# A change to a kernel

A Trainium2 kernel in raw Bass. Each change is traced through the code before it is run; then its result is given, and at the end why.

## The inputs

From the reference program:

~~~python
kernel_name = 'mk_seq_postln_d1_jaxref_r8_6734e9'
~~~

The reference program's inputs, by name, type and shape:

~~~text
L0_attn_x: float32 [8, 256, 128]
L0_attn_Wq: float32 [128, 128]
L0_attn_bq: float32 [128]
L0_attn_Wk: float32 [128, 8]
L0_attn_bk: float32 [8]
L0_attn_Wv: float32 [128, 8]
L0_attn_bv: float32 [8]
L0_attn_Wo: float32 [128, 128]
L0_attn_bo: float32 [128]
L0_ffn_g1: float32 [128]
L0_ffn_g2: float32 [128]
L0_ffn_wq: float32 [128, 1024]
L0_ffn_wk: float32 [128, 256]
L0_ffn_wv: float32 [128, 256]
L0_ffn_wo: float32 [1024, 128]
L0_ffn_router_w: float32 [128, 8]
L0_ffn_router_b: float32 [8]
L0_ffn_w1: float32 [8, 128, 256]
L0_ffn_w2: float32 [8, 128, 256]
L0_ffn_w3: float32 [8, 256, 128]
~~~

## The kernel

This version passes the check below. Parts that the changes do not touch are left out, as marked.

~~~python
from contextlib import ExitStack
import numpy as np
import concourse.bass as bass
from concourse import mybir
F32 = mybir.dt.float32
F32R = mybir.dt.float32r
BF16 = mybir.dt.bfloat16
ALU = mybir.AluOpType
ACT = mybir.ActivationFunctionType
AX = mybir.AxisListType
P = 128
NB, T, C = 8, 256, 128
NT = T // P
NTILES = NB * NT
H = 16
DA = C // H
DB = 64
HKV = 4
G = H // HKV
E, HID = 8, 256
# ... lines 21 to 27 stand in the diff
ROWS = P * 4 * E
assert P * sum(COUNT) < ROWS
GROUPS = [(i, list(range(START[i] + k, START[i] + min(k + 2, COUNT[i])))) for i in range(2) for k in range(0, COUNT[i], 2)]
# ... lines 31 to 38 stand in the diff
BLOCKS = {DIAG0: (0, 0), OFF: (0, 1), DIAG1: (1, 1)}
CHUNKS = [(DIAG0, 0), (DIAG0, 1), (OFF, 0), (DIAG1, 0), (OFF, 1), (DIAG1, 1)]
KINDS_A = [DIAG0, OFF, DIAG1]
CHUNKS_A = [(kind, half) for kind in KINDS_A for half in range(2)]
NCH = len(CHUNKS)
ORDER = [("TA", "tv0"), ("TA", "tv1"), ("MA", "am0"), ("MA", "am1"), ("MB", "bm0"), ("MB", "bm1"),
# ... lines 45 to 51 left out
         ("PA", "qkv"), ("TB", "xfT"), ("SA", "av0"), ("PB", "r00"), ("PB", "r01"), ("PB", "r02"), ("TB", "lg"),
         ("PB", "r10"), ("PB", "r11"), ("PB", "r12"), ("SA", "av1"),
# ... lines 54 to 61 stand in the diff
    def __init__(self, banks):
        self.banks, self.at = banks, {}
# ... lines 64 to 76 stand in the diff
    def bank(self, step, name):
        return self.at[step, name] % self.banks
    def full(self, step, name):
        return self.at[step, name] + 1
    def freed(self, step, name):
        return self.at[step, name] // self.banks
RING = Ring(4)
# ... lines 84 to 101 left out
    before = np.tile(np.tri(E, k=-1, dtype=np.float32).reshape(1, -1), (P, 1))
# ... lines 103 to 124 left out
NROW = 3 * DA
HA = H + 1
HK = HID // P
RG = P // 4
# ... lines 129 to 133 left out
def build(nc, x, Wq, bq, Wk, bk, Wv, bv, Wo, bo, g1, g2, wq, wk, wv, wo, router_w, router_b,
          w1, w2, w3, cf, cb, out):
    with ExitStack() as ctx:
        inv_dram = nc.dram_tensor("inv_dram", (2 * H, P), F32, kind="Internal").ap()
        xs_dram = nc.dram_tensor("xs_dram", (ROWS + NB * T, C), F32, kind="Internal").ap()
        ys_dram = [nc.dram_tensor(f"ys_dram{i}", (P * n + 1, C), F32, kind="Internal").ap()
                   for i, n in enumerate(COUNT)]
        def rows(dram, lo, hi):
            return dram[P * lo:P * hi, :].rearrange("(t p) c -> p t c", p=P)
# ... lines 143 to 146 left out
        def sem(name):
            return ctx.enter_context(nc.semaphore(name))
        ps_st = psum("ps_st", [P, 2, 2, 512])
        ps_r = psum("ps_r", [P, RING.banks, 512])
# ... lines 151 to 161 left out
        before = cft[:, CF_BEFORE:CF_BEFORE + E * E].rearrange("p (e f) -> p e f", e=E)
# ... lines 163 to 180 left out
        z_all = x1_all
        xf_all = x_all
# ... lines 183 to 225 left out
        xe = [flat_q[:, 0:COUNT[0] * C].rearrange("p (t c) -> p t c", c=C),
              flat1[:, 0:COUNT[1] * C].rearrange("p (t c) -> p t c", c=C)]
        ysb = flat_q[:, COUNT[0] * C:COUNT[0] * C + 4 * C].rearrange("p (a t c) -> p a t c", a=2, c=C)
        xgT = [xT_a, xT_b]
# ... lines 230 to 241 left out
        xf = sb("xf", [P, NT, C])
        xfT = sb("xfT", [P, T])
# ... lines 244 to 254 left out
        fstat = late[:, 5 * NTILES * E:5 * NTILES * E + 6 * NTILES].rearrange("p (t x) -> p t x", t=NTILES)
# ... lines 256 to 259 left out
        gidx = sb("gidx", [P, NTILES], mybir.dt.uint32)
# ... lines 261 to 265 left out
        held, first, last = (late[:, 1096 + E * i:1096 + E * (i + 1)] for i in range(3))
# ... lines 267 to 270 left out
        fmv = late[:, 1140:1140 + 2 * NTILES].rearrange("p (t k) -> p t k", k=2)
        froot = late[:, 1172:1172 + 3 * NTILES].rearrange("p (k t) -> p k t", k=3)
        carrier = sb("carrier", [P, 1])
        map_in, share_in, keep_in = sem("map_in"), sem("share_in"), sem("keep_in")
        ch_in = sem("ch_in")
        oh_in, e_in, chain_r = sem("oh_in"), sem("e_in"), sem("chain_r")
        up_full = sem("up_full")
# ... lines 278 to 287 stand in the diff
        first_bias, late_bias = sem("first_bias"), sem("late_bias")
        wb_in = sem("wb_in")
# ... lines 290 to 295 left out
        free = [sem(f"free{b}") for b in range(RING.banks)]
# ... lines 297 to 319 left out
        z_in = sem("z_in")
        xf_in = sem("xf_in")
        xfa_in = sem("xfa_in")
        out_dma = sem("out_dma")
        def pt_b(kind):
            return pt[:, kind % 2]
        def pt_a(kind):
# ... lines 327 to 337 stand in the diff
            eng.wait_ge(full, RING.full(s, name))
            return RING.bank(s, name)
        block = ctx.enter_context(nc.Block())
        @block.sync
        def _(sp):
# ... lines 343 to 346 left out
            sp.wait_ge(prep, 1)
# ... lines 348 to 360 left out
            sp.wait_ge(wb_in, WB_IN)
            sp.wait_ge(zx_in, 1)
            nc.sync.dma_start(xs_dram[0:ROWS, :].rearrange("(e p j) c -> p e (j c)", e=E, p=P),
                              zeros.unsqueeze(1).broadcast_to([P, E, 4 * C])).then_inc(z_dma, 16)
            for i in range(2):
                nc.sync.dma_start(ys_dram[i][P * COUNT[i]:, :], zeros[0:1, 0:C]).then_inc(z_dma, 16)
            def divisors(s):
                sp.wait_ge(inv_sb, s)
# ... lines 369 to 375 left out
            def row_of_max_a(s, t):
                emptied(sp, s, f"nm{t}")
                rows = qta[NROW::RG, :, P * t:P * (t + 1)]
                nc.sync.dma_start(rows.bitcast(F32), nega[t][:, :].bitcast(F32)).then_inc(r_dma[t], 16)
            for s in range(FIRST, NB):
                on = stages(s)
                if s + AHEAD["TA"] == NB:
                    sp.wait_ge(x1_in, NB)
# ... lines 384 to 396 left out
                if "MB" in on:
                    emptied(sp, s, "nmT")
                    for t in range(NT):
                        nc.sync.dma_start(nrow[0:1, :, P * t:P * (t + 1)],
# ... lines 401 to 409 stand in the diff
                    .then_inc(ys_dma[n % 2], 16)
            for i, (lo, hi) in enumerate(FINAL):
                sp.wait_ge(fin_in, i + 1)
                nc.sync.dma_start(out.rearrange("b (t p) c -> p (b t) c", p=P)[:, lo:hi, :],
                                  z_all[:, lo:hi, :]).then_inc(out_dma, 16)
            sp.wait_ge(out_dma, 16 * len(FINAL))
        @block.gpsimd
        def _(pool):
# ... lines 418 to 426 left out
            for u in range(2):
                ins = nc.gpsimd.memset(va[u][:, :, DA:DA + 1], 1.0)
            ins.then_inc(prep, 1)
            def spread_a(n):
# ... lines 431 to 441 left out
                nc.gpsimd.tensor_tensor(places[:, :, :, DA:2 * DA], one, hi_k, ALU.subtract).then_inc(kz_in, 1)
            def add_rotary(s, t):
                for i in range(3):
                    emptied(pool, s, f"p{t}{i}")
                    w = 512 if i < 2 else HKV * DB
                    part = qkr[:, t, 512 * i:512 * i + w]
                    nc.gpsimd.tensor_tensor(part, part, prod[:, (3 * t + i) % 2, 0:w], ALU.add).then_inc(add_in, 1)
            def scatter(i, lo, hi, src):
# ... lines 450 to 465 stand in the diff
                    pool.wait_ge(b_dma, 32 * s)
                    for k in range(HKV // 2):
                        ins = nc.gpsimd.tensor_tensor(
                            oT[:, k], pvb[1 - u][:, k, :, :].rearrange("p t (g c) -> p t g c", g=G), oT[:, k], ALU.mult)
                    ins.then_inc(oT_in, 1)
# ... lines 471 to 475 left out
                if s == FIRST:
                    for z in range(2):
                        nc.gpsimd.memset(kdiag[z][:, :, :, :].bitcast(F32), 0.0).then_inc(zeroed, 1)
                    nc.gpsimd.memset(zeros, 0.0).then_inc(zx_in, 1)
# ... lines 480 to 482 left out
                if "PB" in on:
                    pool.wait_ge(add_in, 6 * (s + 2) + 6)
                    if "SB" in on:
# ... lines 486 to 520 stand in the diff
            def fill(s, name):
                assert next(order) == (s, name)
                b, f = RING.bank(s, name), RING.freed(s, name)
                if f > 0:
                    pe.wait_ge(free[b], f)
                return ps_r[:, b, :]
# ... lines 527 to 547 left out
            def scores_a(s, c):
# ... lines 549 to 559 left out
                for a in range(4):
                    rows = slice(RG * a, RG * a + NROW + 1)
# ... lines 562 to 640 left out
            def project_out(s):
                for t in range(NT):
                    o = fill(s, f"bo{t}")
                    if t == 0:
                        pe.wait_ge(oT_in, 1 + s)
                    for j in range(H // 2):
                        mm = nc.tensor.matmul(o[:, 0:C], oT[:, j % 2, t, j // 2, :], wob[:, j, :],
                                              start=j == 0, stop=j == H // 2 - 1)
                    mm.then_inc(full, 1)
            def turn_tokens(s):
                o = fill(s, "xfT")
                pe.wait_ge(xf_in, s)
                for t in range(NT):
                    mm = nc.tensor.transpose(o[:, P * t:P * (t + 1)], xf[:, t, :], ident)
                mm.then_inc(full, 1)
            def logits(s):
                o = fill(s, "lg")
                emptied(pe, s, "xfT")
                for t in range(NT):
                    nc.tensor.matmul(o[:, E * t:E * (t + 1)], xfT[:, P * t:P * (t + 1)], rw[:, :],
                                     start=True, stop=False)
                    mm = nc.tensor.matmul(o[:, E * t:E * (t + 1)], ones3[:, :], rb3, start=False, stop=True)
                mm.then_inc(full, 1)
# ... lines 664 to 670 stand in the diff
                    first = max(lo, i + 1)
                    mm = nc.tensor.matmul(o[:, :, first - lo:, :], cbt[:, CB_ONES:CB_ONES + P],
                                          oh_b[:, :, i, :].unsqueeze(2).broadcast_to([P, 2, hi - first, E]),
                                          start=False, stop=i == hi - 2, skip_group_check=True)
                mm.then_inc(full, 1)
# ... lines 676 to 682 stand in the diff
                for k in range(lo, hi):
# ... lines 684 to 699 left out
            def scores(s, pair):
# ... lines 701 to 705 left out
                for c, o in zip(chunks, banks):
                    kind, half = CHUNKS[c]
# ... lines 708 to 716 left out
                for c, o in zip(chunks, banks):
                    kind, half = CHUNKS[c]
                    kt, qt = BLOCKS[kind]
                    kk, qq = slice(P * kt, P * (kt + 1)), slice(P * qt, P * (qt + 1))
                    for kl, ql in ((False, False), (True, False), (False, True)):
                        for b in range(2):
                            rows = slice(DB * b, DB * (b + 1))
# ... lines 724 to 787 left out
            def step(s):
# ... lines 789 to 808 left out
                    turn_out(s)
# ... lines 810 to 816 stand in the diff
                    project_out_a(s)
# ... lines 818 to 824 stand in the diff
                maxima(s, 4, 6)
# ... lines 826 to 832 left out
                if "TB" in on:
                    project_out(s)
                maxima_a(s, 8, 10)
                maxima(s, 6, 8)
# ... lines 837 to 842 stand in the diff
                    values(s, 3)
# ... lines 844 to 855 left out
                if "MB" in on:
# ... lines 857 to 863 stand in the diff
                    scores_a(s, 1)
                if "PB" in on:
# ... lines 866 to 872 stand in the diff
                if "SA" in on:
# ... lines 874 to 881 stand in the diff
                        pe.wait_ge(xe_in[i][k], 16)
                o = fill(NB, f"xg{n}")
                for t, tile in enumerate(g):
                    mm = nc.tensor.transpose(o[:, P * t:P * (t + 1)], xe[i][:, tile - START[i], :], ident)
                mm.then_inc(full, 1)
            expert = {}
            def find_experts(n):
                tiles = [tile for _, g in GROUPS[n:n + 2] for tile in g]
                if tiles:
                    pe.wait_ge(map_in, GROUPS[min(n + 1, NG - 1)][0] + 1)
                    _, at = nc.values_load_multi_w_load_instructions(
# ... lines 893 to 898 stand in the diff
                    pe.wait_ge(prod_e, n - 1)
                for t, tile in enumerate(g):
                    mm = nc.tensor.matmul(ps_st[:, n % 2, t, :], xgT[n % 2][:, P * t:P * (t + 1)],
                                          w12_flat[:, bass.ds(expert[tile] * 2, 2 * HID)], start=True, stop=True)
# ... lines 903 to 910 left out
            def down(n, g):
                emptied(pe, NB, f"ht{n}")
                o = fill(NB, f"dn{n}")
                for t, tile in enumerate(g):
                    at = expert.pop(tile)
                    for k in range(HK):
                        mm = nc.tensor.matmul(o[:, C * t:C * (t + 1)], hidT[:, n % 2, t, k, :],
# ... lines 918 to 939 stand in the diff
                    find_experts(n + 1)
# ... lines 941 to 952 left out
        def _(dve):
            def newton(root, chain, at):
                nc.vector.tensor_tensor(root.a[:, :], root.r0[:, :], root.r0[:, :], ALU.mult).then_inc(chain, 1)
                dve.wait_ge(chain, at + 1)
                nc.vector.tensor_tensor(root.a[:, :], root.a[:, :], root.v[:, :], ALU.mult).then_inc(chain, 1)
                dve.wait_ge(chain, at + 2)
                nc.vector.tensor_scalar(root.a[:, :], root.a[:, :], -0.5, 1.5, ALU.mult, ALU.add).then_inc(chain, 1)
                dve.wait_ge(chain, at + 3)
                nc.vector.tensor_tensor(root.r[:, :], root.r0[:, :], root.a[:, :], ALU.mult).then_inc(chain, 1)
                dve.wait_ge(chain, at + 4)
            def mean_square(src, root, chain, at, var):
                for t in range(NT):
                    nc.vector.tensor_tensor_reduce(junk[:, t, :], src[:, t, :], src[:, t, :], 1.0, 0.0, ALU.mult,
                                                   ALU.add, root.ss[:, t:t + 1]).then_inc(chain, 1)
                dve.wait_ge(chain, at + 2)
# ... lines 968 to 1059 left out
            def rotate(s, t):
                n = s + AHEAD["PB"]
                for i in range(3):
                    b = filled(dve, s, f"p{t}{i}")
                    at = 6 * n + (3 * t + i)
# ... lines 1065 to 1069 left out
                    half = DB // 2
# ... lines 1071 to 1074 left out
                    src, m2 = ps_r[:, b, 0:w], prod[:, (3 * t + i) % 2, 0:w]
# ... lines 1076 to 1080 left out
                    nc.vector.tensor_tensor(heads(m2, half, DB), heads(src, 0, half), tab(1, half, DB),
                                            ALU.mult).then_inc(free[b], 1)
            def split(s, t):
                u, n = s % 2, s + AHEAD["PB"]
                for i in range(3):
# ... lines 1086 to 1088 left out
                    src = ps_r[:, b, :].rearrange("p (j t) -> p j t", j=4)
                    if i < 2:
                        ins = nc.vector.tensor_tensor(qlo[u][:, 4 * i:4 * i + 4, cols], src,
                                                      qhi[u][:, 4 * i:4 * i + 4, cols].bitcast(F32), ALU.subtract)
                    else:
                        for k in range(2):
                            half = slice(DB * k, DB * (k + 1))
                            ins = nc.vector.tensor_tensor(klo[u][half, :, cols], src[half, 0:2],
                                                          kdiag[u][half, :, k, cols].bitcast(F32), ALU.subtract)
                    ins.then_inc(free[b], 1)
# ... lines 1099 to 1101 left out
            def step(s):
# ... lines 1103 to 1106 left out
                if "TB" in on:
                    invert(s)
                if "TA" in on:
# ... lines 1110 to 1121 stand in the diff
                maxima(s, 2, 4)
                if "TA" in on:
                    layernorm_a(s)
                if "PB" in on:
                    x1 = x1_all[:, NT * n:NT * (n + 1), :]
                    mean_square(x1, root_p, chain_p, CHAIN_B * n, var_p)
                maxima_a(s, 4, 6)
                maxima(s, 4, 6)
                if "PB" in on:
                    dve.wait_ge(r0_p, n + 1)
                    newton(root_p, chain_p, CHAIN_B * n + 2)
                    for t in range(NT):
                        ins = nc.vector.scalar_tensor_tensor(xn[:, t, :], x1[:, t, :], root_p.r[:, t:t + 1],
                                                             g1b[:, :], ALU.mult, ALU.mult)
                    ins.then_inc(xn_in, 1)
# ... lines 1137 to 1145 left out
                if "TB" in on:
                    dve.wait_ge(r0_t, m + 1)
                    newton(root_t, chain_t, CHAIN_B * m + 2)
                    if m:
                        dve.wait_ge(xfa_in, m)
                    for t in range(NT):
                        ins = nc.vector.scalar_tensor_tensor(xf[:, t, :], y[:, t, :], root_t.r[:, t:t + 1],
                                                             g2b[:, :], ALU.mult, ALU.mult)
                    ins.then_inc(xf_in, 1)
# ... lines 1155 to 1160 left out
                if "PB" in on:
                    split(s, 0)
# ... lines 1163 to 1169 stand in the diff
            at = [0]
            def link(ins):
                at[0] += 1
                ins.then_inc(chain_r, 1)
                dve.wait_ge(chain_r, at[0])
            TT, V = nc.vector.tensor_tensor, nc.vector
            def invert_weights(s, t):
                turned = vb[0][:, :, :, :].rearrange("p t k d -> p (t k d)")
                for k in range(HKV // 2):
                    b = filled(dve, s, f"ws{t}{k}")
                    V.transpose(turned, ps_r[:, b, :]).then_inc(free[b], 1)
# ... lines 1181 to 1184 left out
            def divide_values(s, t):
# ... lines 1186 to 1188 left out
                for k in range(HKV // 2):
                    ins = TT(oT[:, k, t], pvb[s % 2][:, k, t, :].rearrange("p (g c) -> p g c", g=G),
# ... lines 1191 to 1193 left out
                else:
                    ins.then_inc(oT_in, 1)
            def residual(s, m):
                for t in range(NT):
                    b = filled(dve, s, f"bo{t}")
                    TT(y[:, t, :], ps_r[:, b, 0:C], x1_all[:, NT * m + t, :], ALU.add).then_inc(free[b], 1)
                for t in range(NT):
                    emptied(dve, s, f"bo{t}")
                TT(z_all[:, NT * m:NT * (m + 1), :], x1_all[:, NT * m:NT * (m + 1), :], y[:, :, :], ALU.add) \
                    .then_inc(z_in, 1)
            def take_logits(s, m):
                b = filled(dve, s, "lg")
                V.tensor_copy(lg_all[:, NT * m:NT * (m + 1), :],
                              ps_r[:, b, 0:NT * E].rearrange("p (t e) -> p t e", t=NT)).then_inc(free[b], 1)
            def first_choices(part):
# ... lines 1209 to 1215 stand in the diff
                    link(TT(rt[:, 0, here], src, top[:, k, here].unsqueeze(2).broadcast_to([P, n, E]), ALU.is_equal))
                    link(TT(rt[:, 0, here], rt[:, 0, here], down.unsqueeze(1).broadcast_to([P, n, E]), ALU.mult))
                    link(V.tensor_reduce(ru[:, 0, here], rt[:, 0, here], AX.X, ALU.max))
                    link(TT(oh[:, k, here], rt[:, 0, here], ru[:, 0, here].unsqueeze(2).broadcast_to([P, n, E]),
                            ALU.is_equal))
                    if k == 0:
                        link(V.scalar_tensor_tensor(rt[:, 1, here], oh[:, 0, here], -3e38, lg_all[:, here, :],
                                                    ALU.mult, ALU.add))
                        src = rt[:, 1, here]
                link(V.tensor_copy(oh_b[:, :, here, :], oh[:, :, here, :]))
                TT(ru[:, 1, here], top[:, 1, here], top[:, 0, here], ALU.subtract).then_inc(oh_in, 1)
            def admit(part):
# ... lines 1228 to 1234 stand in the diff
                link(TT(rv[:, here], rt[:, 0, here], rt[:, 1, here], ALU.add))
                for k, seen in enumerate((rt[:, 0, here], rv[:, here])):
                    link(V.scalar_tensor_tensor(oh[:, k, here], seen, float(CAP), oh[:, k, here], ALU.is_lt, ALU.mult))
# ... lines 1238 to 1243 left out
            def shares(lo, hi, count):
                here = slice(lo, hi)
                dve.wait_ge(e_in, count)
                link(V.tensor_scalar(ru[:, 3, here], ru[:, 2, here], 1.0, None, ALU.add))
                link(V.reciprocal(score[:, 0, here], ru[:, 3, here]))
                link(TT(score[:, 1, here], ru[:, 2, here], score[:, 0, here], ALU.mult))
                link(V.tensor_reduce(fits[:, :, here], oh[:, :, here], AX.X, ALU.add))
                link(TT(fits[:, :, here], fits[:, :, here], score[:, :, here], ALU.mult))
                link(TT(score[:, :, here], score[:, :, here], fits[:, :, here], ALU.subtract))
                link(TT(wy[:, here], fits[:, 0, here], fits[:, 1, here], ALU.add))
                TT(wx[:, here], score[:, 0, here], score[:, 1, here], ALU.add).then_inc(share_in, 1)
            def slots(i):
                lo, hi = PASSES[i]
# ... lines 1257 to 1263 stand in the diff
                link(V.tensor_reduce(held, over[:, :, :], AX.X, ALU.add))
                link(TT(pref[:, :, :], held.unsqueeze(1).broadcast_to([P, E, E]), before, ALU.mult))
                link(V.tensor_reduce(first, pref[:, :, :], AX.X, ALU.add))
# ... lines 1267 to 1273 stand in the diff
                V.scalar_tensor_tensor(sidx[:, here], slot[:, 0, here], -1.0, slot[:, 1, here], ALU.add, ALU.add) \
                    .then_inc(sc_in, 1)
                link(TT(last, first, held, ALU.add))
                e3 = ended[:, 0:count * E].rearrange("p (t e) -> p t e", e=E)
                link(TT(e3, places[:, 0:count].unsqueeze(2).broadcast_to([P, count, E]),
                        last.unsqueeze(1).broadcast_to([P, count, E]), ALU.is_ge))
                link(V.tensor_reduce(ahead[:, 0:count], e3, AX.X, ALU.add))
                V.tensor_scalar(tmap[:, START[i]:START[i] + count], ahead[:, 0:count], float(E - 1), float(HID),
                                ALU.min, ALU.mult).then_inc(map_in, 1)
                dve.wait_ge(sc_in, i + 1)
                link(V.tensor_scalar(slot[:, 1, here], slot[:, 0, here], 0.0, float(P * sum(COUNT[:i + 1]) + 1),
                                     ALU.is_equal, ALU.mult))
                link(V.scalar_tensor_tensor(gidx[:, here], slot[:, 0, here], float(-1 - P * START[i]), slot[:, 1, here], ALU.add, ALU.add))
# ... lines 1287 to 1304 left out
            def take_hidden(n, g):
                b = filled(dve, NB, f"ht{n}")
                w = len(g) * HID
                V.tensor_copy(hidT[:, n % 2].rearrange("p t k c -> p (t k c)")[:, 0:w], ps_r[:, b, 0:w]) \
                    .then_inc(free[b], 1)
            def take_outputs(n, g):
# ... lines 1311 to 1313 left out
                V.tensor_copy(ysb[:, n % 2, 0:len(g), :], ps_r[:, b, 0:len(g) * C].rearrange("p (t c) -> p t c", c=C)) \
                    .then_inc(free[b], 1)
            def add_kept(lo, hi, count):
                dve.wait_ge(keep_in, count)
                for k in range(lo, hi):
                    kept = xf[:, k - (NTILES - NT), :] if k >= NTILES - NT else xf_all[:, k, :]
                    ins = TT(z_all[:, k, :], z_all[:, k, :], kept, ALU.add)
                link(ins)
# ... lines 1322 to 1352 stand in the diff
                    for t in range(NT):
                        ins = V.scalar_tensor_tensor(xf[:, t, :], y[:, t, :], root_t.r[:, t:t + 1], g2b[:, :],
                                                     ALU.mult, ALU.mult)
                    ins.then_inc(xf_in, 1)
# ... lines 1357 to 1359 left out
                if (n, half) == (4, 0):
                    admit(1)
                if (n, half) == (5, 0):
# ... lines 1363 to 1377 stand in the diff
                between(n, 0)
                if n > 0:
                    take_hidden(n - 1, GROUPS[n - 1][1])
                if n > 1:
                    take_outputs(n - 2, GROUPS[n - 2][1])
                between(n, 1)
# ... lines 1384 to 1393 stand in the diff
            act.wait_ge(prep, 1)
            for b, lo in ((bq, 0), (bk, C), (bv, C + DA)):
# ... lines 1396 to 1401 left out
            def exp_a(s, c):
                n = s + AHEAD["SA"]
                kind, half = CHUNKS_A[c]
# ... lines 1405 to 1408 left out
            def exp(s, c):
                if "SB" in stages(s):
                    kind, half = CHUNKS[c]
# ... lines 1412 to 1415 left out
            def neg_max(s):
# ... lines 1417 to 1419 left out
                nc.scalar.activation(negmax[:, :], ps_r[0:NT * H, b, 0:P], ACT.Copy, scale=-1.0) \
                    .then_inc(free[b], 1)
# ... lines 1422 to 1448 left out
            def take_values(s, i):
                if "SB" in stages(s):
# ... lines 1451 to 1453 left out
                    nc.scalar.activation(pvb[s % 2][:, i % 2, i // 2, :], ps_r[:, b, :], ACT.Copy).then_inc(free[b], 1)
            def take_weights(s, qt):
                if "SB" in stages(s) and s < NB - 1:
# ... lines 1457 to 1459 left out
                    nc.scalar.activation(smb[:, qt, :], ps_r[:, b, :], ACT.Copy).then_inc(free[b], 1)
            def high_parts(s, t):
                u = s % 2
                for i in range(3):
                    b = filled(act, s, f"r{t}{i}")
                    src = ps_r[:, b, :].rearrange("p (j t) -> p j t", j=4)
                    cols = slice(P * t, P * (t + 1))
                    if i < 2:
                        ins = nc.scalar.activation(qhi[u][:, 4 * i:4 * i + 4, cols], src, ACT.Copy)
                    else:
                        for k in range(2):
                            half = slice(DB * k, DB * (k + 1))
                            ins = nc.scalar.activation(kdiag[u][half, :, k, cols], src[half, 0:2], ACT.Copy)
                    ins.then_inc(hi_in, 1)
            def turned_tokens(s):
                b = filled(act, s, "xfT")
                nc.scalar.activation(xfT[:, :], ps_r[:, b, 0:T], ACT.Copy).then_inc(free[b], 1)
            def step(s):
                on, n, m = stages(s), s + AHEAD["PB"], s - 1
                if n == 0:
                    act.wait_ge(zeroed, 6)
                if s == 0:
# ... lines 1482 to 1488 stand in the diff
                take_values(s, 0)
                if "TA" in on:
# ... lines 1491 to 1500 left out
                if "PB" in on:
                    turned_x(s, "bx", xT_b)
# ... lines 1503 to 1508 stand in the diff
                if "PA" in on:
                    turned_x(s, "ax", xT_a)
                if "SA" in on:
                    exp_a(s, 0)
# ... lines 1513 to 1519 stand in the diff
                    exp_a(s, 2)
                    exp_a(s, 3)
# ... lines 1522 to 1531 left out
                    turned_a(s, "qT", qta)
                    turned_a(s, "kT", kta)
# ... lines 1534 to 1539 stand in the diff
                act.wait_ge(up_full, n + 1)
                if n > 1:
# ... lines 1542 to 1551 stand in the diff
                    filled(act, NB, f"ht{n - 2}")
# ... lines 1553 to 1565 stand in the diff
                    weigh(*PASSES[1], 2)
                    nc.scalar.preload_act_table_set("gelu_and_others")
# ... lines 1568 to 1584 left out
~~~

## The check

Each version is built for the chip and then run in the instruction-level simulator with its race detector on. The run must end, and the outputs must be finite and agree with the reference within bounds. A version can fail by a data race, a semaphore race, a deadlock, NaN or inf, wrong values, a read of memory that it has not written, or a refusal by the build. The simulator fills memory that was never written with NaN and refuses most reads of bytes that still belong to an earlier tile.

## Change 1, to the kernel above

~~~diff
--- before.py
+++ after.py
@@ -21,7 +21,8 @@
 CAP = NB * T // E
 EPS_LN, EPS_RMS = 1e-5, 1e-6
 NEG = -1e30
-PASSES = [(0, NTILES - 2 * NT), (NTILES - 2 * NT, NTILES)]
+NB0 = NB - 3
+PASSES = [(0, NB0 * NT), (NB0 * NT, NTILES)]
 PARTS = PASSES
 COUNT = [hi - lo + E - 1 for lo, hi in PASSES]
 START = [0, COUNT[0]]
@@ -31,8 +32,8 @@
 NG = len(GROUPS)
 NG0 = (COUNT[0] + 1) // 2
 CHUNKS_X = [[(START[i] + k, START[i] + min(k + 4, COUNT[i])) for k in range(0, COUNT[i], 4)] for i in range(2)]
-GATHERS = [(0, 6), (6, 12), (12, 16)]
-FINAL = PASSES
+GATHERS = [(0, 5), (5, 10), (10, 13), (13, 16)]
+FINAL = [(0, 10), (10, 13), (13, 16)]
 QA = DA * (H + 1)
 QB = (H + HKV) * DB
 DIAG0, OFF, DIAG1 = 0, 1, 2
@@ -54,8 +55,12 @@
          ("PA", "qT0"), ("PA", "qT1"), ("PA", "kT0"), ("PA", "kT1")]
 AHEAD = {"PA": 4, "MA": 3, "SA": 3, "TA": 2, "PB": 2, "MB": 1, "SB": 0, "TB": -1}
 FIRST = -AHEAD["PA"]
-AT_LAST = {"bv0": ["bv0", "cnt0"], "sm0": ["ws00", "ws01", "rk0"], "bv3": [], "sm1": ["ws10", "ws11", "bv3"]}
-BETWEEN = {(0, 1): ["bo0", "bo1"], (2, 1): ["xfT"], (3, 0): ["lg"], (4, 0): ["cnt1"], (5, 0): ["rk1"]}
+ROUTED = [NB - 2, NB]
+IN_STEP = {NB - 2: {"bv0": [(NB - 2, "bv0"), (NB - 2, "cnt0")], "sm0": [(NB - 2, "sm0"), (NB - 2, "rk0")]},
+           NB - 1: {"sm0": [(NB - 1, "ws00"), (NB - 1, "ws01")], "bv3": [], "xfT": [], "lg": [],
+                    "sm1": [(NB, "xg0"), (NB - 1, "ws10"), (NB - 1, "ws11"), (NB - 1, "bv3")]}}
+BETWEEN = {(0, 0): [(NB - 1, "xfT")], (0, 1): [(NB, "bo0"), (NB, "bo1")], (1, 0): [(NB - 1, "lg")],
+           (2, 0): [(NB, "xfT")], (3, 0): [(NB, "lg")], (4, 0): [(NB, "cnt1")], (5, 0): [(NB, "rk1")]}
 def stages(step):
     return {x for x, a in AHEAD.items() if 0 <= step + a < NB}
 class Ring:
@@ -64,13 +69,12 @@
         for step in range(FIRST, NB):
             for stage, name in ORDER:
                 if stage in stages(step):
-                    for n in AT_LAST.get(name, [name]) if step == NB - 1 else [name]:
-                        self.add(step, n)
-        self.add(NB, "xg0")
+                    for at, n in IN_STEP.get(step, {}).get(name, [(step, name)]):
+                        self.add(at, n)
         for n in range(NG + 1):
-            for name in BETWEEN.get((n, 0), []) + [f"ht{n - 1}"] * (n > 0) + [f"xg{n + 1}"] * (n + 1 < NG) \
-                    + [f"dn{n - 2}"] * (n > 1) + BETWEEN.get((n, 1), []):
-                self.add(NB, name)
+            for at, name in BETWEEN.get((n, 0), []) + [(NB, f"ht{n - 1}")] * (n > 0) \
+                    + [(NB, f"xg{n + 1}")] * (n + 1 < NG) + [(NB, f"dn{n - 2}")] * (n > 1) + BETWEEN.get((n, 1), []):
+                self.add(at, name)
         self.add(NB, f"dn{NG - 1}")
     def add(self, step, name):
         self.at[step, name] = len(self.at)
@@ -278,10 +282,12 @@
         a_in = sem("a_in")
         prod_e = sem("prod_e")
         hid_in = sem("hid_in")
-        zx_in, z_dma, sc_in, sc_dma = sem("zx_in"), sem("z_dma"), sem("sc_in"), sem("sc_dma")
+        zx_in, z_dma, sc_in = sem("zx_in"), sem("z_dma"), sem("sc_in")
+        sc_dma = [sem("sc_dma0"), sem("sc_dma1")]
         xe_in = [[sem(f"xe_in{i}{k}") for k in range(len(CHUNKS_X[i]))] for i in range(2)]
         ys_dma = [sem("ys_dma0"), sem("ys_dma1")]
-        yg_in = [sem(f"yg_in{i}") for i in range(len(GATHERS))]
+        yg_even_odd = [sem("yg_even"), sem("yg_odd")]
+        yg_last = [sem("yg_last0"), sem("yg_last1")]
         chain_f, fin_in = sem("chain_f"), sem("fin_in")
         inv_sb = sem("inv_sb")
         id_in, w_in, c_in, bias_in = sem("id_in"), sem("w_in"), sem("c_in"), sem("bias_in")
@@ -327,11 +333,11 @@
             return pt[:, 2 + kind % 2]
         def counted(part):
             lo, hi = PARTS[part]
-            return ps_r[:, RING.bank(NB - (part == 0), f"cnt{part}"), 0:2 * (hi - lo) * E] \
+            return ps_r[:, RING.bank(ROUTED[part], f"cnt{part}"), 0:2 * (hi - lo) * E] \
                 .rearrange("p (k t e) -> p k t e", k=2, t=hi - lo)
         def ranked(i):
             lo, hi = PASSES[i]
-            return ps_r[:, RING.bank(NB - 1 + i, f"rk{i}"), 0:(hi - lo + 1) * E].rearrange("p (t e) -> p t e", e=E)
+            return ps_r[:, RING.bank(ROUTED[i], f"rk{i}"), 0:(hi - lo + 1) * E].rearrange("p (t e) -> p t e", e=E)
         def emptied(eng, s, name):
             eng.wait_ge(free[RING.bank(s, name)], RING.freed(s, name) + 1)
         def filled(eng, s, name):
@@ -401,9 +407,6 @@
                                           negmax[H * t:H * (t + 1), :]).then_inc(n_dma, 16)
             sp.wait_ge(oT_in, 1 + NB - 1)
             nc.sync.dma_start(w3s, w3.rearrange("e (k p) c -> p e k c", p=P)).then_inc(w3_in, 16)
-            sp.wait_ge(sc_dma, 16 * (PASSES[0][1] - PASSES[0][0]))
-            for k, (lo, hi) in enumerate(CHUNKS_X[0]):
-                nc.sync.dma_start(xe[0][:, lo:hi, :], rows(xs_dram, lo, hi)).then_inc(xe_in[0][k], 16)
             for n, (i, g) in enumerate(GROUPS):
                 emptied(sp, NB, f"dn{n}")
                 nc.sync.dma_start(rows(ys_dram[i], g[0] - START[i], g[-1] + 1 - START[i]), ysb[:, n % 2, 0:len(g), :]) \
@@ -450,16 +453,24 @@
                 pool.wait_ge(sc_in, i + 1)
                 pool.wait_ge(z_dma, 48)
                 for k in range(lo, hi):
+                    if k > 1:
+                        pool.wait_ge(sc_dma[k % 2], 16 * (k // 2))
                     nc.gpsimd.indirect_dma_start(xs_dram[:, :], bass.IndirectOffsetOnAxis(sidx[:, k:k + 1], 0),
-                                                 src[:, k - lo, :], None).then_inc(sc_dma, 16)
+                                                 src[:, k - lo, :], None).then_inc(sc_dma[k % 2], 16)
+            def load_slots(i):
+                for a in range(2):
+                    pool.wait_ge(sc_dma[a], 8 * PASSES[i][1])
+                for k, (lo, hi) in enumerate(CHUNKS_X[i]):
+                    nc.gpsimd.dma_start(xe[i][:, lo - START[i]:hi - START[i], :], rows(xs_dram, lo, hi)) \
+                        .then_inc(xe_in[i][k], 16)
             def keep_inputs(lo, hi, src):
                 for k in range(lo, hi):
                     ins = nc.gpsimd.tensor_tensor(src[:, k - lo, :], src[:, k - lo, :],
                                                   wx[:, k:k + 1].broadcast_to([P, C]), ALU.mult)
                 ins.then_inc(keep_in, 1)
-            def gather(k, i, f):
+            def gather(k, i, landed):
                 nc.gpsimd.indirect_dma_start(yg[i][:, k - PASSES[i][0], :], None, ys_dram[i][:, :],
-                                             bass.IndirectOffsetOnAxis(gidx[:, k:k + 1], 0)).then_inc(yg_in[f], 16)
+                                             bass.IndirectOffsetOnAxis(gidx[:, k:k + 1], 0)).then_inc(landed, 16)
             for s in range(FIRST, NB):
                 on, u, m = stages(s), s % 2, s - 1
                 if "TB" in on:
@@ -486,35 +497,36 @@
                         pool.wait_ge(full, RING.full(s, "sm1"))
                     nc.gpsimd.tensor_copy(vb[u][:, :, :, :].rearrange("p t k d -> p t (k d)"), qkr[:, :, QB:]) \
                         .then_inc(v_in, 1)
+                if s == ROUTED[0]:
+                    pool.wait_ge(xfa_in, NB0)
+                    scatter(0, *PASSES[0], xf_all)
+                    load_slots(0)
                 if s == NB - 1:
-                    pool.wait_ge(xfa_in, NB - 2)
-                    scatter(0, *PASSES[0], xf_all)
+                    pool.wait_ge(share_in, 1)
+                    keep_inputs(*PASSES[0], xf_all)
                 if "TB" in on:
                     pool.wait_ge(xf_in, m + 1)
                     nc.gpsimd.tensor_copy(xf_all[:, NT * m:NT * (m + 1), :], xf[:, :, :]).then_inc(xfa_in, 1)
-            lo, hi = PASSES[0]
-            pool.wait_ge(sc_dma, 16 * (hi - lo))
-            pool.wait_ge(share_in, 1)
-            keep_inputs(lo, hi, xf_all)
+            lo, hi = PASSES[1]
             pool.wait_ge(xfa_in, NB - 1)
             pool.wait_ge(xf_in, NB)
-            scatter(1, NTILES - 2 * NT, NTILES - NT, xf_all[:, NTILES - 2 * NT:, :])
-            scatter(1, NTILES - NT, NTILES, xf)
-            pool.wait_ge(sc_dma, 16 * NTILES)
-            for k, (lo, hi) in enumerate(CHUNKS_X[1]):
-                nc.gpsimd.dma_start(xe[1][:, lo - START[1]:hi - START[1], :], rows(xs_dram, lo, hi)) \
-                    .then_inc(xe_in[1][k], 16)
+            scatter(1, lo, hi - NT, xf_all[:, lo:, :])
+            scatter(1, hi - NT, hi, xf)
+            load_slots(1)
             pool.wait_ge(share_in, 2)
-            keep_inputs(NTILES - 2 * NT, NTILES - NT, xf_all[:, NTILES - 2 * NT:, :])
-            keep_inputs(NTILES - NT, NTILES, xf)
+            keep_inputs(lo, hi - NT, xf_all[:, lo:, :])
+            keep_inputs(hi - NT, hi, xf)
             for a in range(2):
                 pool.wait_ge(ys_dma[a], 16 * ((NG0 + 1 - a) // 2))
             for k in range(*PASSES[0]):
-                gather(k, 0, k // 6)
+                if k > 1:
+                    pool.wait_ge(yg_even_odd[k % 2], 16 * (k // 2))
+                gather(k, 0, yg_even_odd[k % 2])
             for a in range(2):
                 pool.wait_ge(ys_dma[a], 16 * ((NG + 1 - a) // 2))
-            for k in range(*PASSES[1]):
-                gather(k, 1, 2)
+            for part in range(2):
+                for k in range(*GATHERS[2 + part]):
+                    gather(k, 1, yg_last[part])
         @block.tensor
         def _(pe):
             order = iter(RING.at)
@@ -664,7 +676,7 @@
             def counts(part):
                 lo, hi = PARTS[part]
                 pe.wait_ge(oh_in, part + 1)
-                fill(NB - (part == 0), f"cnt{part}")
+                fill(ROUTED[part], f"cnt{part}")
                 o = counted(part)
                 nc.tensor.matmul(o, tri, oh_b[:, :, lo:hi, :], start=True, stop=False, skip_group_check=True)
                 for i in range(hi - 1):
@@ -676,7 +688,7 @@
             def ranks(i):
                 lo, hi = PASSES[i]
                 pe.wait_ge(ch_in, i + 1)
-                fill(NB - 1 + i, f"rk{i}")
+                fill(ROUTED[i], f"rk{i}")
                 o = ranked(i)
                 nc.tensor.matmul(o[:, 0:hi - lo, :], tri, chosen[:, lo:hi, :], start=True, stop=False,
                                  skip_group_check=True)
@@ -810,7 +822,7 @@
                 if "SB" in on:
                     pe.wait_ge(v_in, s + 1)
                 values(s, 0)
-                if s == NB - 1:
+                if s == ROUTED[0]:
                     counts(0)
                 maxima_a(s, 2, 4)
                 if "TA" in on:
@@ -818,7 +830,7 @@
                 maxima(s, 2, 4)
                 values(s, 1)
                 weights(s, 0)
-                if s == NB - 1:
+                if s == ROUTED[0]:
                     ranks(0)
                 scores(s, 1)
                 maxima_a(s, 4, 6)
@@ -837,6 +849,8 @@
                 if "PB" in on:
                     project(s, 0)
                 if s == NB - 1:
+                    turn_slots(0, *GROUPS[0])
+                    find_experts(0)
                     weights(s, 1)
                     values(s, 3)
                 else:
@@ -857,7 +871,7 @@
                     max_rows(s)
                 if "PA" in on:
                     project_a(s)
-                if "TB" in on:
+                if "TB" in on and s < NB - 1:
                     turn_tokens(s)
                 if "SA" in on:
                     values_a(s, 0)
@@ -866,7 +880,7 @@
                     turn_qk(s, 0)
                 if "SA" in on:
                     scores_a(s, 2)
-                if "TB" in on:
+                if "TB" in on and s < NB - 1:
                     logits(s)
                 if "PB" in on:
                     turn_qk(s, 1)
@@ -874,8 +888,6 @@
                     values_a(s, 1)
                 if "PA" in on:
                     turn_qk_a(s)
-            for s in range(FIRST, NB):
-                step(s)
             def turn_slots(n, i, g):
                 for k, (lo, hi) in enumerate(CHUNKS_X[i]):
                     if lo <= g[0] < hi:
@@ -893,6 +905,8 @@
                         tmap[0:1, tiles[0]:tiles[-1] + 1], engines=[mybir.EngineType.PE],
                         min_val=0, max_val=(E - 1) * HID)
                     expert.update(zip(tiles, at))
+            for s in range(FIRST, NB):
+                step(s)
             def up(n, i, g):
                 emptied(pe, NB, f"xg{n}")
                 if n > 1:
@@ -918,22 +932,20 @@
                                               w3_flat[:, bass.ds(at + C * k, C)], start=k == 0, stop=k == HK - 1)
                 mm.then_inc(full, 1)
             def between(n, half):
-                for name in BETWEEN.get((n, half), []):
+                for at, name in BETWEEN.get((n, half), []):
                     if name == "cnt1":
                         counts(1)
                     if name == "rk1":
                         ranks(1)
                     if name == "bo0":
-                        project_out(NB)
+                        project_out(at)
                     if name == "xfT":
-                        turn_tokens(NB)
+                        turn_tokens(at)
                     if name == "lg":
-                        logits(NB)
+                        logits(at)
             pe.wait_ge(w12_in, 32)
             pe.wait_ge(w3_in, 16)
             pe.wait_ge(probs_b, NB * E_B)
-            turn_slots(0, *GROUPS[0])
-            find_experts(0)
             for n, (i, g) in enumerate(GROUPS):
                 up(n, i, g)
                 if n % 2:
@@ -1110,12 +1122,13 @@
                     normalise_a(s)
                 maxima_a(s, 0, 2)
                 maxima(s, 0, 2)
-                if s == NB - 1:
+                if s == ROUTED[0]:
                     first_choices(0)
                     admit(0)
                     slots(0)
+                    shares(*PASSES[0], 1)
+                if s == NB - 1:
                     invert_weights(s, 0)
-                    shares(*PASSES[0], 1)
                 maxima_a(s, 2, 4)
                 if "TA" in on:
                     residual_a(s)
@@ -1163,7 +1176,7 @@
                 if s == NB - 1:
                     divide_values(s, 0)
                     invert_weights(s, 1)
-                if "TB" in on:
+                if "TB" in on and s < NB - 1:
                     take_logits(s, m)
                 if "PB" in on:
                     split(s, 1)
@@ -1209,7 +1222,7 @@
                 lo, hi = PARTS[part]
                 n = hi - lo
                 here = slice(lo, hi)
-                emptied(dve, NB - 2 + 2 * part, "lg")
+                emptied(dve, (NB0, NB)[part], "lg")
                 src = lg_all[:, here, :]
                 for k in range(2):
                     link(V.tensor_reduce(top[:, k, here], src, AX.X, ALU.max))
@@ -1228,7 +1241,7 @@
                 lo, hi = PARTS[part]
                 n = hi - lo
                 here = slice(lo, hi)
-                s = NB - (part == 0)
+                s = ROUTED[part]
                 b = filled(dve, s, f"cnt{part}")
                 V.tensor_copy(rt[:, :, here], counted(part)).then_inc(free[b], 1)
                 emptied(dve, s, f"cnt{part}")
@@ -1257,7 +1270,7 @@
                 n, count = hi - lo, COUNT[i]
                 here = slice(lo, hi)
                 dve.wait_ge(ch_in, i + 1)
-                b = filled(dve, NB - 1 + i, f"rk{i}")
+                b = filled(dve, ROUTED[i], f"rk{i}")
                 total = ranked(i)[:, n, :]
                 link(TT(over[:, :, :], total.unsqueeze(2).broadcast_to([P, E, 4]),
                         full_tiles.unsqueeze(1).broadcast_to([P, E, 4]), ALU.is_gt))
@@ -1267,7 +1280,7 @@
                 link(V.tensor_scalar(last, first, float(P), float(P * START[i]), ALU.mult, ALU.add))
                 TT(rt[:, 0, here], ranked(i)[:, 0:n, :], last.unsqueeze(1).broadcast_to([P, n, E]), ALU.add) \
                     .then_inc(free[b], 1)
-                emptied(dve, NB - 1 + i, f"rk{i}")
+                emptied(dve, ROUTED[i], f"rk{i}")
                 link(TT(rt[:, 0, here], rt[:, 0, here], chosen[:, here], ALU.mult))
                 link(V.tensor_reduce(slot[:, 0, here], rt[:, 0, here], AX.X, ALU.max))
                 link(V.scalar_tensor_tensor(slot[:, 1, here], slot[:, 0, here], 0.0, spare[:, here], ALU.is_equal, ALU.mult))
@@ -1322,31 +1335,36 @@
             def add_outputs(part):
                 lo, hi = GATHERS[part]
                 i = part // 2
-                dve.wait_ge(yg_in[part], 16 * (hi - lo))
+                if i == 0:
+                    for a in range(2):
+                        dve.wait_ge(yg_even_odd[a], 16 * ((hi + 1 - a) // 2))
+                else:
+                    dve.wait_ge(yg_last[part - 2], 16 * (hi - lo))
                 for k in range(lo, hi):
                     ins = V.scalar_tensor_tensor(z_all[:, k, :], yg[i][:, k - PASSES[i][0], :], wy[:, k:k + 1],
                                                  z_all[:, k, :], ALU.mult, ALU.add)
                 link(ins)
-            def layernorm(f):
-                lo, hi = FINAL[f]
-                for i in range(lo, hi):
-                    ins = V.bn_stats(fstat[:, i, :], z_all[:, i, :])
+                for k in range(lo, hi):
+                    ins = V.bn_stats(fstat[:, k, :], z_all[:, k, :])
                 link(ins)
+            def layernorm(lo, hi, parts):
                 for i in range(lo, hi):
                     ins = V.bn_aggr(fmv[:, i, :], fstat[:, i, :])
                 link(ins)
                 fv, fa, fr = (froot[:, x, lo:hi] for x in range(3))
                 link(V.tensor_scalar(fv, fmv[:, lo:hi, 1], EPS_LN, None, ALU.add))
                 newton_root(fv, fa, fr)
-                for i in range(lo, hi):
-                    ins = V.tensor_scalar(z_all[:, i, :], z_all[:, i, :], fmv[:, i, 0:1], froot[:, 2, i:i + 1],
-                                          ALU.subtract, ALU.mult)
-                ins.then_inc(fin_in, 1)
+                for first, end in parts:
+                    for i in range(first, end):
+                        ins = V.tensor_scalar(z_all[:, i, :], z_all[:, i, :], fmv[:, i, 0:1], froot[:, 2, i:i + 1],
+                                              ALU.subtract, ALU.mult)
+                    ins.then_inc(fin_in, 1)
             def between(n, half):
                 if (n, half) == (0, 1):
                     residual(NB, NB - 1)
                     mean_square(y, root_t, chain_t, CHAIN_B * (NB - 1), var_t)
                 if (n, half) == (1, 0):
+                    take_logits(NB - 1, NB - 2)
                     dve.wait_ge(var_t, NB)
                     newton_root(root_t.v[:, :], root_t.a[:, :], root_t.r[:, :])
                     dve.wait_ge(xfa_in, NB - 1)
@@ -1363,15 +1381,17 @@
                     slots(1)
                 if (n, half) == (8, 1):
                     shares(*PASSES[1], 2)
+                if (n, half) == (10, 1):
+                    dve.wait_ge(z_in, NB)
+                    add_kept(0, 5, 1)
+                if (n, half) == (11, 1):
+                    add_kept(5, 10, 1)
                 if (n, half) == (12, 1):
-                    dve.wait_ge(z_in, NB)
-                    add_kept(0, 6, 1)
-                if (n, half) == (13, 1):
-                    add_kept(6, 12, 1)
+                    add_kept(10, 16, 3)
                 if (n, half) == (14, 1):
-                    add_kept(12, 16, 3)
+                    add_outputs(0)
                 if (n, half) == (15, 1):
-                    add_outputs(0)
+                    add_outputs(1)
             divide_values(NB - 1, 1)
             for n, (i, g) in enumerate(GROUPS):
                 gate(n, g)
@@ -1384,10 +1404,10 @@
             take_hidden(NG - 1, GROUPS[NG - 1][1])
             take_outputs(NG - 2, GROUPS[NG - 2][1])
             take_outputs(NG - 1, GROUPS[NG - 1][1])
-            add_outputs(1)
-            layernorm(0)
+            layernorm(*FINAL[0], FINAL[0:1])
             add_outputs(2)
-            layernorm(1)
+            add_outputs(3)
+            layernorm(FINAL[1][0], FINAL[2][1], FINAL[1:])
         @block.scalar
         def _(act):
             nc.scalar.dma_start(x_all[:, 0:NT, :], x[0].rearrange("(t p) c -> p t c", p=P)).then_inc(x0_in, 16)
@@ -1482,7 +1502,7 @@
                     act.wait_ge(z_dma, 48)
                 exp(s, 0)
                 exp(s, 1)
-                if s == NB - 1:
+                if s == ROUTED[0]:
                     weigh(*PASSES[0], 1)
                 if "TA" in on:
                     take_turned(s)
@@ -1503,6 +1523,8 @@
                 exp(s, 5)
                 if "TB" in on:
                     inverse_root(root_t, var_t, ln_t, r0_t, m + 1)
+                if s == NB - 1:
+                    take_slots(0, GROUPS[0][1])
                 take_values(s, 3)
                 take_weights(s, 1)
                 neg_max_a(s, 1)
@@ -1513,7 +1535,7 @@
                     exp_a(s, 1)
                 if "MB" in on:
                     neg_max(s)
-                if "TB" in on:
+                if "TB" in on and s < NB - 1:
                     turned_tokens(s)
                 if "SA" in on:
                     take_values_a(s, 0)
@@ -1534,6 +1556,10 @@
             def weigh(lo, hi, count):
                 act.wait_ge(oh_in, count)
                 nc.scalar.activation(ru[:, 2, lo:hi], ru[:, 1, lo:hi], ACT.Exp).then_inc(e_in, 1)
+            def take_slots(n, g):
+                b = filled(act, NB, f"xg{n}")
+                w = len(g) * P
+                nc.scalar.activation(xgT[n % 2][:, 0:w], ps_r[:, b, 0:w], ACT.Copy).then_inc(free[b], 1)
             for s in range(FIRST, NB):
                 step(s)
             def copy(n, g):
@@ -1542,10 +1568,6 @@
                     act.wait_ge(prod_e, n - 1)
                 t = len(g)
                 nc.scalar.activation(asb[:, n % 2, 0:t, :], ps_st[:, n % 2, 0:t, 0:HID], ACT.Copy).then_inc(a_in, 1)
-            def take_slots(n, g):
-                b = filled(act, NB, f"xg{n}")
-                w = len(g) * P
-                nc.scalar.activation(xgT[n % 2][:, 0:w], ps_r[:, b, 0:w], ACT.Copy).then_inc(free[b], 1)
             def gelu(n, g):
                 act.wait_ge(prod_e, n + 1)
                 if n > 1:
@@ -1553,13 +1575,14 @@
                 t = len(g)
                 nc.scalar.activation(hid[:, n % 2, 0:t, :], gated[:, n % 2, 0:t, :], ACT.Gelu).then_inc(hid_in, 1)
             nc.scalar.preload_act_table_set("gelu_and_others")
-            take_slots(0, GROUPS[0][1])
             for n, (i, g) in enumerate(GROUPS):
                 copy(n, g)
+                if n == 0:
+                    turned_tokens(NB - 1)
                 if n + 1 < NG:
                     take_slots(n + 1, GROUPS[n + 1][1])
                 gelu(n, g)
-                if n == 2:
+                if n == 1:
                     turned_tokens(NB)
                 if n == 7:
                     nc.scalar.preload_act_table_set("natural_log_exp_and_others")
~~~

### Trace

1. Diff, in order.
- Constants: `NB0 = 5`, `PASSES = [(0,10),(10,16)]`, so `COUNT = [17,13]`, `START = [0,17]`, `NG0 = 9`, `NG = 16`; `GATHERS` has 4 parts, `FINAL` has 3.
- Ring tables: `ROUTED = [6, 8]`; `IN_STEP` puts `cnt0` and `rk0` in step 6, and `xg0` inside step 7; step 7's `xfT` and `lg` move to `BETWEEN`.
- Semaphores: `sc_dma` becomes two; `yg_in` becomes `yg_even_odd` and `yg_last`.
- SP: the load of `xe[0]` is removed.
- Pool: paced scatters, `load_slots`, scatter of pass 0 at step 6, `keep_inputs` at step 7, paced gathers.
- PE: `counts(0)` and `ranks(0)` at step 6; `turn_slots(0)` and `find_experts(0)` at step 7; late `turn_tokens` and `logits`.
- DVE: routing of part 0 at step 6, new places for kept inputs and outputs, `bn_stats` moved into `add_outputs`.
- ACT: `weigh` at step 6, `take_slots(0)` at step 7, `turned_tokens(7)` and `turned_tokens(8)` in the group loop.

2. Group counts. Pass 0 has 17 tiles, 9 groups, the last being [16]. Pass 1 has 13 tiles, 7 groups, from [17,18] to [29]. Does any `find_experts` straddle the passes? `find_experts(8)` covers groups 8 and 9, tiles 16 to 18, and waits for `map_in` 2. It is called after `up(7)`; `slots(1)` runs on DVE at (5,0) and needs `rk1` from PE at (5,0). Closed. `ended` and `places` need at most 17 tiles, against 19 before. The size behind `flat1` and `yg[1]` is in omitted lines.

3. Are the inputs of part 0 ready at step 6? Step s handles batch s-1 in TB. `emptied(dve, (NB0, NB)[part], "lg")` waits for step 5's `lg`, which is batch 4, tiles 8 and 9. `pool.wait_ge(xfa_in, NB0)` waits for five copies, batches 0 to 4. Both match tiles 0 to 9.

4. Scatter counts. For k=2 the wait is 16 on `sc_dma[0]`, met only by k=0. For k=9, 64 on `sc_dma[1]`. `load_slots(0)` waits 80 on each, which is five DMAs of 16. In pass 1, k=10 waits 80 and the end waits 128 = 8·16. The Trainium skill's DMA page warns that two DMAs in flight sharing a semaphore can fill each other's count; here each parity has one in flight. Closed.

5. Gather counts. For pass 0, `ys_dma[0]` must reach 16·5 (groups 0,2,4,6,8) and `ys_dma[1]` 16·4. Ten gathers alternate; `add_outputs(0)` with hi=5 waits 48 and 32 (k = 0,2,4 and 1,3). k=6 is issued only after 48 on its semaphore. `add_outputs(1)` waits 80 and 80. `yg_last` gets three gathers each and waits 48. Closed.

6. Does `keep_inputs(*PASSES[0], xf_all)` at step 7 overwrite rows that scatters still read? `load_slots(0)` earlier on the same engine waited for all ten scatters. Closed. Whether `flat_q` overlaps a buffer live at step 6 rests on omitted lines.

7. Ring order against engine order at step 6. Active stages: MB (6+1=7 < 8), SB, TB. PB, SA, MA, TA and PA are over. At the old place, step 7, MB was over too, since 7+1=8. So the routing now sits beside live `maxima(s, ...)` calls.

PE at step 6, from contiguous printed lines: `values(s, 0)`, `counts(0)`, `maxima_a(s, 2, 4)` (inactive), the TA part (inactive), `maxima(s, 2, 4)`, `values(s, 1)`, `weights(s, 0)`, `ranks(0)`.
`fill` asserts that ring order equals this call order. `ORDER` lists `("MB", "bm0"), ("MB", "bm1")` as ring entries, two for the `maxima(s, 0, 2)` call, so the next call takes bm2 and bm3. The entries are then bv0, cnt0, bm2, bm3, bv1, sm0, rk0.

8. Number rk0 as X. Then sm0 = X-1, bv1 = X-2, bm3 = X-3, bm2 = X-4. `RING = Ring(4)` and `bank` is `self.at[step, name] % self.banks`, so rk0 takes the bank of bm2. `fill` does `pe.wait_ge(free[b], f)` with f = X//4, which includes the release of bm2.

Who releases bm2? The consumer is `maxima(s, 2, 4)` in DVE's `step`; its body is omitted, but ACT's printed step has no maxima call and Pool cannot read PSUM.

9. DVE at step 6: `maxima(s, 0, 2)`, then
`first_choices(0)`, `admit(0)`, `slots(0)`, `shares(...)`, and only then `maxima_a(s, 2, 4)` and `maxima(s, 2, 4)`.
`admit(0)` waits for cnt0, which PE issues before bm2; that proceeds. `slots(0)` runs `b = filled(dve, ROUTED[i], f"rk{i}")`, a wait of `full` for entry X, so X+1.
`full` rises once per filled entry in PE order. It cannot reach X+1 until PE passes `ranks(0)`, whose fill waits for bm2's release. DVE releases bm2 only after `slots(0)`.

10. Can another path break this? ACT takes bv1 and sm0, which frees X-2 and X-1 but not X-4. PE is in order, and DVE is strict FIFO according to the Trainium skill's tensor engine page, so maxima cannot overtake. `ch_in` 2nd-hand waits do not matter: even with `ch_in` at 1 PE stops on `free[b]`. The cycle is DVE waits for rk0, PE waits for bm2, DVE holds bm2.
Was it absent before? At step 7 MB is not in `stages(7)`, so no bm entries stood before rk0.

11. Remaining places. Step 7: PE calls `turn_slots(0)`, `find_experts(0)`, `weights(s, 1)`, `values(s, 3)`, matching `IN_STEP` (xg0, ws10, ws11, bv3). ACT takes xg0 before `take_values(s, 3)`. DVE `take_logits(7, 6)` at (1,0) matches `BETWEEN[(1,0)]`, with `turned_tokens(7)` at n=0 before it. `layernorm(10,16, FINAL[1:])` increments `fin_in` twice, making three in all, as SP expects. Nothing wrong in these.

12. Weighing. The bank cycle at step 6 does not depend on timing; it follows from four banks, the printed PE order and the printed DVE order. It rests on bm2 and bm3 being one ring entry each and released by DVE, which the names and calls support. Possible overlaps of `flat_q` or `flat1` are unprovable and the first would come later, as its load needs `sc_in` from the stuck `slots(0)`. The forecast is a deadlock in step 6.

Verdict before the run: it deadlocks (chance of passing: 10 in 100).

### Result

The version deadlocked.

~~~text
DeadlockException: Deadlock detected!
simulate(): machine quiescent with 61 timeline(s) still parked — deadlock:
  core 0 I-179: parked on SemWait { wait: SyncWait { sync_type: semaphore, id: 149, ant_name: Some("free0"), wait_mode: sem_ge_imm, wait_value: Some(124), wait_reg: None }, receive_overhead_ns: 0 }
  core 0 I-3245: parked on SemWait { wait: SyncWait { sync_type: semaphore, id: 152, ant_name: Some("free3"), wait_mode: sem_ge_imm, wait_value: Some(120), wait_reg: None }, receive_overhead_ns: 29 }
~~~

## Trying a fix

Step 9 found it. `free3` at 120 fits its `rk0` fill with X = 483, the entry after `bm2` (479) on that bank. `slots(0)` must follow DVE's `maxima(s, 2, 4)`, while `admit(0)` must stay ahead of it. The `free0` wait is likely SP, downstream.

~~~diff
--- before.py
+++ after.py
@@ -1126,6 +1126,4 @@
                     first_choices(0)
                     admit(0)
-                    slots(0)
-                    shares(*PASSES[0], 1)
                 if s == NB - 1:
                     invert_weights(s, 0)
@@ -1134,4 +1132,7 @@
                     residual_a(s)
                 maxima(s, 2, 4)
+                if s == ROUTED[0]:
+                    slots(0)
+                    shares(*PASSES[0], 1)
                 if "TA" in on:
                     layernorm_a(s)
~~~

DVE now takes `cnt0`, then `bm2` and `bm3`, then `rk0`, which is PE's order, and `maxima(s, 4, 6)` still follows `rk0` on both sides. The chain counts on `chain_r` move with their instructions. What remains is what the deadlock hid: `xe[0]` in `flat_q` and the routing scratch are now written at step 6, and their aliases stand in left-out lines. That leaves a moderate risk of a race. Chance of passing: 72 in 100.

The patched version passed the check.

The pass confirms that the cycle is gone and that no second fault stood behind it in the simulator; the patched version was not run on a chip. The patch cures the fault and adds no wait. The try asked too much in one point: by the printed waits `admit(0)` need not stay ahead of `maxima(s, 2, 4)`. Only `first_choices(0)` must, since PE waits for `oh_in` before `cnt0`. The bank of `cnt0` (X-5) is next filled for `sm0` (X-1), after `bm2` and `bm3`. It keeps the routing at step 6 and gives up only the place of `slots(0)` and `shares(*PASSES[0], 1)` ahead of `maxima(s, 2, 4)`. The aliases of `flat_q` and the routing scratch stay in left-out lines, so the pass alone speaks for them.

## Why change 1 failed

The rule that decides the case is in the code: `bank` reuses a bank every four entries, and PE and DVE each run their calls in order. Before a consumer waits for a fill, it must therefore release those entries on which that fill depends and which it releases itself. The Trainium skill's tensor engine page states strict FIFO for VectorE and in-order matmuls on TensorE.

Before the change the routing ran in step 7, where MB is not active, so no maxima entries stood between `cnt0` and `rk0`. A chip would hang on the same semaphore waits (not run).

The trace in hindsight. The forecast was right. Steps 7 to 9 decided it: the ring order against DVE's call order. Step 8 rested on the left-out body of `maxima`, and step 7 inferred the names bm2 and bm3, since part of `ORDER` is left out. The result and the place of the repair support both. The open doubts of steps 2 and 6 about `flat1` and `flat_q` are settled for the simulator only, by the patched version, which keeps those lines.

To carry over. When a producer–consumer pair moves to another step of a shared in-order ring, list the entries that are live before it in the new step. Those that lie a ring size or more before it must be released before it can be filled: directly the one exactly a ring size back, and the older ones through the fills in between. Check that the consumer engine releases its own among these before it waits for the moved entry, and that no other engine's release of one waits, even indirectly, for something the consumer does only later. Entries nearer than a ring size may still be held.
